# A change to a kernel

A Trainium2 kernel in Tile. Each change is traced through the code before it is run; then its result is given, and at the end why.

## The inputs

From the reference program:

~~~python
kernel_name = 'mk_sandwich_d1_jaxref_r8_07be8e'
~~~

The reference program's inputs, by name, type and shape:

~~~text
L0_attn_hidden_states: float32 [8, 512, 128]
L0_attn_Wq: float32 [256, 128]
L0_attn_Wk: float32 [256, 128]
L0_attn_Wv: float32 [1024, 128]
L0_attn_Wo: float32 [128, 1024]
L0_attn_g_weight: float32 [64]
L0_ffn_Wqkv: float32 [6, 128, 3072]
L0_ffn_q_scale: float32 [6, 64]
L0_ffn_k_scale: float32 [6, 64]
L0_ffn_Wo: float32 [6, 1024, 128]
L0_ffn_ln_g: float32 [6, 128]
L0_ffn_ln_b: float32 [6, 128]
L0_ffn_W1: float32 [6, 128, 682]
L0_ffn_b1: float32 [6, 682]
L0_ffn_W2: float32 [6, 341, 128]
L0_ffn_b2: float32 [6, 128]
~~~

## The kernel

This version passes the check below.

~~~python
from contextlib import ExitStack
import concourse.bass as bass
import concourse.tile as tile
from concourse import mybir
from concourse._compat import with_exitstack
from concourse.masks import make_identity
F32 = mybir.dt.float32
BF16 = mybir.dt.bfloat16
AF = mybir.ActivationFunctionType
ALU = mybir.AluOpType
AX = mybir.AxisListType
PSUM = bass.MemoryType.PSUM
P = 128
DM = 128
H = 16
FD = 16
HD = 64
W = 32
NEG = -(2.0**100)
EPS = 1e-5
FILL = 16
IN_STEP = 98
@with_exitstack
def sandwich_kernel(ctx: ExitStack, tc: tile.TileContext, ins: dict, out: bass.AP):
    nc = tc.nc
    x_d = ins["L0_attn_hidden_states"]
    B, N, _ = x_d.shape
    NB = N // P
    assert B >= 2
    DEPTH = ins["L0_ffn_Wqkv"].shape[0]
    INNER = H * HD
    DI = ins["L0_ffn_W2"].shape[1]
    CH = [(c, min(P, DI - c)) for c in range(0, DI, P)]
    NCH = len(CH)
    const = ctx.enter_context(tc.tile_pool(name="const", bufs=1))
    ident = const.tile([P, P], F32, tag="ident", name="ident")
    make_identity(nc, ident)
    identb = const.tile([P, P], BF16, tag="identb", name="identb")
    nc.vector.tensor_copy(identb, ident)
    eps = const.tile([P, 1], F32, tag="eps", name="eps")
    nc.vector.memset(eps, EPS)
    dram = ctx.enter_context(tc.tile_pool(name="dram", bufs=1, space=bass.MemoryType.DRAM))
    x1 = [dram.tile([P, NB, DM], F32, tag=f"x1_{b}", name=f"x1_{b}") for b in range(B)]
    state = [const.tile([P, N + 1], F32, tag=f"state_{b}", name=f"state_{b}") for b in range(B)]
    for b in range(B):
        nc.vector.memset(state[b][HD:P, 0:1], 0.0)
    NV = 3 * DEPTH + 2 * NCH * DEPTH
    vec = const.tile([P, NV + 1], F32, tag="vec", name="vec")
    g_c, b_c, b2_c = (vec[:, i * DEPTH : (i + 1) * DEPTH] for i in range(3))
    b1_c = vec[:, 3 * DEPTH : NV].rearrange("p (c l) -> p c l", l=DEPTH)
    gw = vec[:, NV : NV + 1]
    mask = const.tile([P, 2 * W], BF16, tag="mask", name="mask")
    mask0 = const.tile([P, 2 * W], BF16, tag="mask0", name="mask0")
    each = const.tile([2 * W, P], BF16, tag="each", name="each")
    for a in range(2):
        for w in range(4):
            nc.vector.tensor_copy(
                each[W * a : W * (a + 1), W * w : W * (w + 1)], ident[W * a : W * (a + 1), W * a : W * (a + 1)]
            )
    def transposed(ps, src, rows, cols):
        nc.tensor.transpose(ps[:cols, :rows], src, ident[:rows, :rows])
    tables, exps, divisions, copies, pcopies, maxima = [], [], [], [], [], []
    def log_and_exp(behind):
        ld = nc.scalar.preload_act_table_set("natural_log_exp_and_others")
        if behind is not None:
            issue_behind(ld, behind)
        tables.append(ld)
    def gelu_only():
        ld = nc.scalar.preload_act_table_set("gelu_and_others")
        issue_behind(ld, pcopies[-1])
        issue_behind(ld, exps[-1])
        tables.append(ld)
    def issue_behind(later, earlier):
        tc.add_manual_dep(
            later.ins, earlier.ins.name,
            mybir.DependencyInfo(mybir.DependencyClass.NoSync, mybir.DependencyReason.DATA),
            reason="order on an engine",
        )
    def inverse_root(dst, src, bias=0.0):
        ln = nc.scalar.activation(dst, src, AF.Ln, bias=bias)
        issue_behind(ln, tables[-1])
        exps.append(nc.scalar.activation(dst, dst, AF.Exp, scale=-0.5))
    def layer_norm(pool, dst, src, nb, by_log=False, later=False):
        st = pool.tile([P, nb, 6], F32, tag="ln_st", name="ln_st")
        mv = pool.tile([P, nb, 2], F32, tag="ln_mv", name="ln_mv")
        rs = pool.tile([P, nb], F32, tag="ln_rs", name="ln_rs")
        for j in range(nb):
            nc.vector.bn_stats(st[:, j, :], src[:, j, :])
        for j in range(nb):
            nc.vector.bn_aggr(mv[:, j, :], st[:, j, :])
        if by_log:
            inverse_root(rs, mv[:, :, 1], eps)
        else:
            nc.vector.tensor_scalar(rs, mv[:, :, 1], EPS, None, ALU.add)
            nc.scalar.activation(rs, rs, AF.Sqrt)
            nc.vector.reciprocal(rs, rs)
        def last(behind=None):
            for j in range(nb):
                t = nc.vector.tensor_scalar(
                    dst[:, j, :], src[:, j, :], mv[:, j, 0:1], rs[:, j : j + 1], ALU.subtract, ALU.mult
                )
                if behind is not None:
                    issue_behind(t, behind)
        if later:
            return last
        last()
    psum = ctx.enter_context(tc.tile_pool(name="psum", bufs=2, space=PSUM))
    wl = ctx.enter_context(tc.tile_pool(name="wl", bufs=2))
    f2 = ctx.enter_context(tc.tile_pool(name="f2", bufs=2))
    f3 = ctx.enter_context(tc.tile_pool(name="f3", bufs=3))
    f1 = ctx.enter_context(tc.tile_pool(name="f1", bufs=1))
    HF = HD // 2
    NP = H // 2
    NQ = H // 4
    xin = {}
    def load_x(b):
        t = f2.tile([P, NP, W + P], F32, tag="kT", name=f"xin_{b}")
        xin[b] = t.rearrange("p a b -> p (a b)")[:, : NB * DM].rearrange("p (n d) -> p n d", d=DM)
        nc.sync.dma_start(xin[b], x_d[b].rearrange("(n p) d -> p n d", p=P))
    tw = wl.tile([P, 3, 2, 512], F32, tag="wqkv", name="tw")
    a_w = ins["attn_w"].rearrange("p (t s c) -> p t s c", t=3, s=2)
    nc.sync.dma_start(tw[:, 0], a_w[:, 0])
    load_x(0)
    nc.sync.dma_start(tw[:, 1], a_w[:, 1])
    nc.sync.dma_start(tw[:, 2], a_w[:, 2])
    nc.sync.dma_start(vec, ins["vectors"])
    wqk = tw[:, 0]
    wvT = tw[:, 1].rearrange("p s c -> p (s c)")
    woT = tw[:, 2].rearrange("p s (c d) -> p (s c) d", d=DM)
    keep = const.tile([P, P], F32, tag="keep", name="keep")
    nc.gpsimd.memset(keep, 1.0)
    nc.gpsimd.affine_select(
        out=keep, in_=keep, compare_op=ALU.is_ge, fill=0.0, base=0, pattern=[[1, P]], channel_multiplier=-1,
    )
    same = const.tile([P, P], F32, tag="same", name="same")
    nc.vector.memset(same, 0.0)
    for a in range(2):
        nc.vector.memset(same[HD * a : HD * (a + 1), HD * a : HD * (a + 1)], 1.0)
    eps4 = const.tile([P, 1], F32, tag="eps4", name="eps4")
    nc.vector.memset(eps4, 4.0 * EPS)
    t = f3.tile([P, 2, 512], F32, tag="v0", name="tri")
    tri = t.rearrange("p a b -> p (a b)")[:, : 2 * P].rearrange("p (a b) -> p a b", b=P)
    nc.gpsimd.memset(tri, 0.0)
    nc.gpsimd.affine_select(
        out=tri[:, 0, :], in_=tri[:, 0, :], compare_op=ALU.is_ge, fill=NEG,
        base=0, pattern=[[1, P]], channel_multiplier=-1,
    )
    nc.gpsimd.affine_select(
        out=tri[:, 1, :], in_=tri[:, 1, :], compare_op=ALU.is_ge, fill=NEG,
        base=0, pattern=[[-1, P]], channel_multiplier=1,
    )
    for qd in range(4):
        r = slice(qd * W, (qd + 1) * W)
        nc.vector.tensor_copy(mask[r].rearrange("p (s j) -> p s j", s=2), tri[r, :, r])
    nc.vector.tensor_copy(mask0, mask)
    nc.vector.memset(mask0[0:W, 0:W], NEG)
    NG = NQ * B
    bt = [dict() for _ in range(B)]
    gr = [dict() for _ in range(NG)]
    def norm_in(b):
        if b + 1 < B:
            load_x(b + 1)
        bt[b]["xl"] = xl = f1.tile([P, NB, DM], F32, tag="xn", name=f"xl_{b}")
        layer_norm(f2, xl, xin.pop(b), NB, by_log=True)
    def in_by_features(b):
        xl = bt[b].pop("xl")
        ps = psum.tile([P, NB, P], F32, tag="tr", name="tr")
        for j in range(NB):
            transposed(ps[:, j, :], xl[:, j, :], P, P)
        bt[b]["xlT"] = xlT = f2.tile([P, N], F32, tag="ge", name=f"xlT_{b}")
        nc.scalar.copy(xlT, ps.rearrange("p a b -> p (a b)"))
        cb = f2.tile([P, NB], F32, tag="cb", name=f"cb_{b}")
        nc.vector.memset(cb[:, 0:1], 0.0)
        nc.vector.tensor_reduce(cb[:, 1:NB], ps[:, : NB - 1, :], AX.X, ALU.add)
        for j in range(2, NB):
            nc.vector.tensor_tensor(cb[:, j : j + 1], cb[:, j : j + 1], cb[:, j - 1 : j], ALU.add)
        bt[b]["cb"] = cb
    def sums_before(b):
        ps = psum.tile([P, NP, NB], F32, tag="tr", name="vs")
        for c in range(NP):
            nc.tensor.matmul(ps[:, c, :], wvT[:, c * P : (c + 1) * P], bt[b]["cb"], start=True, stop=True)
        bt[b]["vs"] = vs = f2.tile([P, NP, NB], F32, tag="vs", name=f"vs_{b}")
        nc.vector.tensor_copy(vs, ps)
    def project_qk(G):
        b, g = divmod(G, NQ)
        gr[G]["qk"] = qk = f2.tile([P, 2, N], F32, tag="pe", name=f"tqk_{G}")
        for s in range(2):
            ps = psum.tile([P, N], F32, tag="tr", name="qk")
            nc.tensor.matmul(ps, wqk[:, s, g * P : (g + 1) * P], bt[b]["xlT"], start=True, stop=True)
            nc.scalar.copy(qk[:, s], ps)
    def project_v(G):
        b, g = divmod(G, NQ)
        gr[G]["v"] = v = f3.tile([P, NB, 4 * HD], F32, tag="v0", name=f"tv_{G}")
        for j0 in range(0, NB, 2):
            ps = psum.tile([P, 2, 4 * HD], F32, tag="tr", name="vv")
            for j in range(2):
                nc.tensor.matmul(
                    ps[:, j], bt[b]["xlT"][:, (j0 + j) * P : (j0 + j + 1) * P],
                    wvT[:, g * 4 * HD : (g + 1) * 4 * HD], start=True, stop=True,
                )
            nc.vector.tensor_copy(v[:, j0 : j0 + 2], ps)
    STEPS = [[0], [1], [2, 3]]
    steps = [(G, s) for G in range(NG) for s in range(len(STEPS))]
    def squares(k):
        G, s = steps[k]
        qk = gr[G]["qk"]
        sc = [psum.tile([P, 2, N], F32, tag="mm", name="sc") for _ in range(2)]
        at_, places = 0, []
        for m in STEPS[s]:
            n = N - m * P
            for h in range(4):
                r = slice(32 * h, 32 * h + 32)
                nc.tensor.matmul(
                    sc[h // 2][:, h % 2, at_ : at_ + n],
                    qk[r, 1, m * P : (m + 1) * P], qk[r, 0, m * P :], start=True, stop=True,
                    skip_group_check=True,
                )
            places.append((m, at_, n))
            at_ += n
        am = f2.tile([P, 4, 512], F32, tag=("qk", "v2")[k % 2], name="am")
        for i in range(2):
            nc.scalar.activation(
                am[:, 2 * i : 2 * i + 2, :at_], sc[i][:, :, :at_], AF.Square, bias=1.0, scale=0.25
            )
        for m, o, n in places:
            nc.vector.scalar_tensor_tensor(
                am[:, :, o : o + P], am[:, :, o : o + P], 1.0,
                keep.unsqueeze(1).to_broadcast([P, 4, P]), ALU.add, ALU.mult,
            )
        gr[G]["am", s] = am, places
    def weigh(k):
        G, s = steps[k]
        b, g = divmod(G, NQ)
        if s == 0:
            gr[G]["y"] = psum.tile([P, 2, N], F32, tag="s", name="y", bufs=1)
        y, v = gr[G]["y"], gr[G]["v"]
        am, places = gr[G].pop(("am", s))
        for m, o, n in places:
            for h in range(4):
                r = slice(HD * (h % 2), HD * (h % 2 + 1))
                nc.tensor.matmul(
                    y[r, h // 2, m * P :], v[:, m, h * HD : (h + 1) * HD], am[:, h, o : o + n],
                    start=(m == 0), stop=(m == NB - 1), skip_group_check=True,
                )
        if s == len(STEPS) - 1:
            yT = f2.tile([P, 2, NB, P], F32, tag="sq", name="yT")
            with tc.high_priority():
                for i in range(2):
                    nc.vector.tensor_tensor(
                        yT[:, i], y[:, i].rearrange("p (n m) -> p n m", m=P),
                        bt[b]["vs"][:, 2 * g + i, :].unsqueeze(2).to_broadcast([P, NB, P]), ALU.add,
                    )
            ysq = f2.tile([P, 2, N], F32, tag="t1", name="ysq")
            nc.scalar.activation(ysq, yT.rearrange("p a n m -> p a (n m)"), AF.Square)
            gr[G]["yT"], gr[G]["ysq"] = yT, ysq
    def head_norm(G):
        yT, ysq = gr[G].pop("yT"), gr[G].pop("ysq")
        rs = f2.tile([P, 2, N], F32, tag="t2", name="rs")
        for i in range(2):
            ps = psum.tile([P, N], F32, tag="tr", name="ms")
            nc.tensor.matmul(ps, same, ysq[:, i], start=True, stop=True)
            ln = nc.scalar.activation(rs[:, i], ps, AF.Ln, bias=eps4, scale=1.0 / HD)
            issue_behind(ln, tables[-1])
        exps.append(nc.scalar.activation(rs, rs, AF.Exp, scale=-0.5))
        gr[G]["yn"] = yn = f1.tile([P, 2, N], F32, tag=("qT", "pT", "on", "oT")[G % NQ], name="yn")
        nc.vector.scalar_tensor_tensor(
            yn.rearrange("p a n -> p (a n)"), yT.rearrange("p a n m -> p (a n m)"), gw,
            rs.rearrange("p a n -> p (a n)"), ALU.mult, ALU.mult,
        )
    def attn_out(b):
        po = psum.tile([P, NB, DM], F32, tag="tr", name="po")
        for nb in range(NB):
            for c in range(NP):
                nc.tensor.matmul(
                    po[:, nb, :], gr[NQ * b + c // 2]["yn"][:, c % 2, nb * P : (nb + 1) * P], woT[:, c, :],
                    start=(c == 0), stop=(c == NP - 1),
                )
        xr = f1.tile([P, NB, DM], F32, tag="xr", name="xr")
        nc.sync.dma_start(xr, x_d[b].rearrange("(n p) d -> p n d", p=P))
        t = f1.tile([P, NCH, N], F32, tag="gT", name="ao")
        ao = t[:, 0].rearrange("p (n d) -> p n d", d=DM)
        layer_norm(f2, ao, po, NB, by_log=True)
        nc.gpsimd.tensor_tensor(xr, xr, ao, ALU.add)
        nc.sync.dma_start(x1[b], xr)
        t = f1.tile([P, N], F32, tag="xnT", name="xs")
        bt[b]["xs"] = xs = t.rearrange("p (n d) -> p n d", d=DM)
        layer_norm(f2, xs, xr, NB, by_log=True)
    def to_state(b):
        xs = bt[b].pop("xs")
        ps = psum.tile([P, NB, P], F32, tag="tr", name="tr")
        for j in range(NB):
            transposed(ps[:, j, :], xs[:, j, :], P, P)
        pf = ps.rearrange("p a b -> p (a b)")
        for a in range(2):
            r = slice(HD * a, HD * (a + 1))
            nc.vector.tensor_copy(state[b][r, a : N + a], pf[r])
    def slot(k):
        G, ph = divmod(k, len(STEPS))
        b, g = divmod(G, NQ)
        if k < len(steps):
            squares(k)
        if ph == 0 and 0 <= G - 2 < NG:
            head_norm(G - 2)
        if ph == 1 and G + 1 < NG:
            project_qk(G + 1)
        if ph == 2 and G + 1 < NG:
            project_v(G + 1)
        if g == 0 and ph == 1 and b + 1 < B:
            norm_in(b + 1)
        if g == 1 and ph == 0 and b + 1 < B:
            in_by_features(b + 1)
        if g == 1 and ph == 1 and b + 1 < B:
            sums_before(b + 1)
        if g == 1 and ph == 2 and b >= 1 and k < len(steps):
            attn_out(b - 1)
        if g == 2 and ph == 2 and b >= 1 and k < len(steps):
            to_state(b - 1)
        if 0 <= k - 2 < len(steps):
            weigh(k - 2)
    rot = const.tile([P, 4, NB, HD], F32, tag="rot", name="rot")
    nc.sync.dma_start(rot, ins["rotary"].rearrange("k (n p) d -> p k n d", p=P))
    qks = const.tile([P, 2, DEPTH, HD], F32, tag="qks", name="qks")
    for s, nm in enumerate(("q_scale", "k_scale")):
        nc.sync.dma_start(
            qks[:, s].rearrange("p l d -> p (l d)"),
            ins[f"L0_ffn_{nm}"].rearrange("l d -> (l d)").partition_broadcast(P),
        )
    def load_layer(l):
        wqkv = wl.tile([P, 3, 2, 512], F32, tag="wqkv", name=f"wqkv_{l}")
        nc.sync.dma_start(
            wqkv, ins["L0_ffn_Wqkv"][l].rearrange("p (t s c) -> p t s c", t=3, s=2)
        )
        wo = wl.tile([P, NP, DM], F32, tag="wo", name=f"wo_{l}")
        nc.sync.dma_start(wo, ins["L0_ffn_Wo"][l].rearrange("(c p) d -> p c d", p=P))
        w1 = wl.tile([P, 2 * DI], F32, tag="w1", name=f"w1_{l}")
        nc.sync.dma_start(w1, ins["L0_ffn_W1"][l])
        w2 = wl.tile([P, NCH, DM], F32, tag="w2", name=f"w2_{l}")
        for c, (c0, cn) in enumerate(CH):
            nc.sync.dma_start(w2[:cn, c, :], ins["L0_ffn_W2"][l, c0 : c0 + cn, :])
        tab = wl.tile([P, 4, NB, HD], F32, tag="tab", name=f"tab_{l}")
        for s in range(2):
            sc = qks[:, s, l, :]
            nc.gpsimd.tensor_tensor(
                tab[:, 2 * s], rot[:, 2 * s], sc.unsqueeze(1).to_broadcast([P, NB, HD]), ALU.mult
            )
            for a, o in ((0, HF), (HF, 0)):
                nc.gpsimd.tensor_tensor(
                    tab[:, 2 * s + 1, :, a : a + HF],
                    rot[:, 2 * s + 1, :, a : a + HF],
                    sc[:, o : o + HF].unsqueeze(1).to_broadcast([P, NB, HF]),
                    ALU.mult,
                )
        return dict(wqkv=wqkv, wo=wo, w1=w1, w2=w2, tab=tab)
    def proj(u, s):
        L, b, j = u["L"], u["b"], u["j"]
        wqkv, tab = L["wqkv"], L["tab"]
        lhs = state[b][:, j * P : (j + 1) * P]
        if s == 0:
            u["ss"] = f2.tile([P, 2, H], F32, tag="ss", name="ss")
            u["qk"] = f2.tile([P, 2, H, 2, HF], F32, tag="qk", name="qk")
        ss, qk = u["ss"], u["qk"]
        ps = psum.tile([P, 2, H, HF], F32, tag="mm", name="mm")
        for a in range(2):
            nc.tensor.matmul(
                ps[:, a].rearrange("p h d -> p (h d)"), lhs, wqkv[:, s, a, :], start=True, stop=True
            )
        sq = f2.tile([P, H, 2, HF], F32, tag="sq", name="sq")
        t1 = f2.tile([P, 2, H, HF], F32, tag="t1", name="t1")
        t2 = f2.tile([P, 2, H, HF], F32, tag="t2", name="t2")
        def turned():
            nc.vector.tensor_tensor(
                t2, ps[:, ::-1],
                tab[:, 2 * s + 1, j, :].rearrange("p (a d) -> p a d", a=2).unsqueeze(2)
                .to_broadcast([P, 2, H, HF]),
                ALU.mult,
            )
        def straight():
            nc.vector.tensor_tensor(
                t1, ps,
                tab[:, 2 * s, j, :].rearrange("p (a d) -> p a d", a=2).unsqueeze(2)
                .to_broadcast([P, 2, H, HF]),
                ALU.mult,
            )
        def squared(a):
            nc.scalar.activation(sq[:, :, a, :], ps[:, a], AF.Square)
        turned()
        straight()
        squared(0)
        squared(1)
        u["sq", s] = sq
        nc.gpsimd.tensor_tensor(qk[:, s].rearrange("p h a d -> p a h d"), t1, t2, ALU.add)
    def sum_squares(u, s):
        su = nc.vector.tensor_reduce(
            u["ss"][:, s], u["sq", s].rearrange("p h a d -> p h (a d)"), AX.X, ALU.add
        )
        if divisions:
            issue_behind(su, divisions[-1])
    def unit_length(u):
        ss, qk = u["ss"], u["qk"]
        inverse_root(ss, ss)
        nc.gpsimd.tensor_scalar(ss, ss, 1e12, None, ALU.min)
        for i in range(2):
            t = qk[:, i].rearrange("p h a d -> p h (a d)")
            nc.gpsimd.tensor_tensor(
                t, t, ss[:, i, :].unsqueeze(2).to_broadcast([P, H, HD]), ALU.mult
            )
    def values(u):
        L, b, j = u["L"], u["b"], u["j"]
        lhs = state[b][:, j * P : (j + 1) * P]
        v0 = f3.tile([P, 2, 512], F32, tag="v0", name="v0")
        ps = psum.tile([P, 2, 512], F32, tag="mm", name="mm")
        for p in range(2):
            nc.tensor.matmul(ps[:, p, :], lhs, L["wqkv"][:, 2, p, :], start=True, stop=True)
        u["v0"], u["v0ps"] = v0, ps
    def spread(u):
        j, v0 = u["j"], u["v0"]
        cp = nc.scalar.copy(v0, u.pop("v0ps"))
        if copies:
            issue_behind(cp, copies[-1])
        v2 = f2.tile([P, 4, 512], F32, tag="v2", name="v2")
        for p in range(2):
            if j == 0:
                nc.gpsimd.memset(v2[HD * p : HD * p + W, 0, :], 0.0)
            else:
                nc.sync.dma_start(v2[HD * p : HD * p + W, 0, :], u["B"]["v0"][P - W : P, p, :])
            nc.sync.dma_start(v2[HD * p + W : HD * (p + 1), 0, :], v0[0:W, p, :])
            for w in range(1, 4):
                nc.sync.dma_start(
                    v2[HD * p : HD * (p + 1), w, :], v0[W * (w - 1) : W * (w + 1), p, :]
                )
        u["B"]["v0"] = v0
        u["v2"] = v2
    def by_features(u, c, which=(0, 1)):
        j, qk, B_ = u["j"], u["qk"], u["B"]
        if c == 0:
            u["qT"] = f1.tile([P, NP, P], F32, tag="qT", name="qT")
            if j == 0:
                B_["kT"] = f2.tile([P, NP, W + P], F32, tag="kT", name="kT")
                nc.gpsimd.memset(B_["kT"][:, :, :W], 0.0)
            u["kT"] = B_["kT"]
        for s in which if isinstance(which, tuple) else (which,):
            ps = psum.tile([P, 4, P], F32, tag="tr", name="tr")
            for i in range(4):
                h0 = 2 * (c + i)
                transposed(ps[:, i, :], qk[:, s, h0 : h0 + 2].rearrange("p h a d -> p (h a d)"), P, P)
            dst = u["qT"][:, c : c + 4, :] if s == 0 else u["kT"][:, c : c + 4, W:]
            with tc.high_priority():
                copies.append(nc.scalar.copy(dst, ps))
        if c == NP - 4 and s == 1 and j < NB - 1:
            B_["kT"] = f2.tile([P, NP, W + P], F32, tag="kT", name="kT")
            nc.gpsimd.tensor_copy(B_["kT"][:, :, :W], u["kT"][:, :, P:])
    def scores(u):
        qT, kT = u["qT"], u["kT"]
        sp = psum.tile([P, 2, NP, 2 * W], F32, tag="s", name="sp", bufs=1)
        for p in range(2):
            r = slice(W * p, W * (p + 1))
            lhs, mk = (identb, mask0) if u["j"] == 0 else (each[r], mask[r])
            nc.tensor.matmul(
                sp[:, p], lhs, mk.unsqueeze(1).to_broadcast([lhs.shape[0], NP, 2 * W]),
                start=True, stop=False, skip_group_check=True,
            )
        for pair in range(NP):
            for w in range(4):
                for p in range(2):
                    nc.tensor.matmul(
                        sp[W * w : W * (w + 1), p, pair, :],
                        qT[HD * p : HD * (p + 1), pair, W * w : W * (w + 1)],
                        kT[HD * p : HD * (p + 1), pair, W * w : W * (w + 2)],
                        start=False, stop=True, skip_group_check=True,
                    )
        mx = f2.tile([P, 2, NP], F32, tag="mx", name="mx")
        with tc.high_priority():
            maxima.append(nc.vector.tensor_reduce(mx, sp, AX.X, ALU.max, negate=True))
        pe = f2.tile([P, NP, 2, 2 * W], F32, tag="pe", name="pe")
        for pair in range(NP):
            for p in range(2):
                ex = nc.scalar.activation(
                    pe[:, pair, p, :], sp[:, p, pair, :], AF.Exp, bias=mx[:, p, pair : pair + 1]
                )
                issue_behind(ex, tables[-1])
        exps.append(ex)
        su = f2.tile([P, NP, 2], F32, tag="su", name="su")
        nc.vector.tensor_reduce(su, pe, AX.X, ALU.add)
        nc.vector.reciprocal(su, su)
        u["pe"], u["su"] = pe, su
    def by_keys(u):
        pe = u["pe"]
        u["pT"] = pT = f1.tile([P, NP, P], F32, tag="pT", name="pT")
        for c in range(0, NP, 4):
            ps = psum.tile([P, 4, P], F32, tag="tr", name="tr")
            for i in range(4):
                transposed(ps[:, i, :], pe[:, c + i].rearrange("p a k -> p (a k)"), P, P)
            with tc.high_priority():
                pcopies.append(nc.scalar.copy(pT[:, c : c + 4, :], ps))
    def weigh_values(u):
        v2, pT, su = u["v2"], u["pT"], u["su"]
        po = psum.tile([P, 2, NP, HD], F32, tag="s", name="po", bufs=1)
        for pair in range(NP):
            for w in range(4):
                for p in range(2):
                    r = slice(HD * p, HD * (p + 1))
                    nc.tensor.matmul(
                        po[W * w : W * (w + 1), p, pair, :],
                        pT[r, pair, W * w : W * (w + 1)],
                        v2[r, w, HD * pair : HD * (pair + 1)],
                        start=True, stop=True,
                    )
        u["on"] = on = f1.tile([P, NP, 2, HD], F32, tag="on", name="on")
        with tc.high_priority():
            dv = nc.vector.tensor_tensor(
                on.rearrange("t c p d -> t p c d"), po,
                su.rearrange("t c p -> t p c").unsqueeze(3).to_broadcast([P, 2, NP, HD]), ALU.mult,
            )
        divisions.append(dv)
    def out_by_features(u):
        on = u["on"]
        u["oT"] = oT = f1.tile([P, NP, P], F32, tag="oT", name="oT")
        for c in range(0, NP, 4):
            ps = psum.tile([P, 4, P], F32, tag="tr", name="tr")
            for i in range(4):
                transposed(ps[:, i, :], on[:, c + i].rearrange("p a d -> p (a d)"), P, P)
            with tc.high_priority():
                nc.scalar.copy(oT[:, c : c + 4, :], ps)
    def out_project(u):
        L, b, j, oT = u["L"], u["b"], u["j"], u["oT"]
        py = psum.tile([P, P], F32, tag="s", name="py", bufs=1)
        for c in range(NP):
            nc.tensor.matmul(py, L["wo"][:, c, :], oT[:, c, :], start=(c == 0), stop=(c == NP - 1))
        for a in range(2):
            r = slice(HD * a, HD * (a + 1))
            sl = state[b][r, j * P + a : (j + 1) * P + a]
            with tc.high_priority():
                nc.vector.tensor_tensor(sl, py[r], sl, ALU.add)
    def feed_norm(u):
        b = u["b"]
        ps = psum.tile([P, NB, P], F32, tag="mm", name="nx")
        for j in range(NB):
            transposed(ps[:, j, :], state[b][:, j * P : (j + 1) * P], P, P)
        u["xn"] = xn = f1.tile([P, NB, DM], F32, tag="xn", name="xn")
        u["normed"] = layer_norm(f2, xn, ps, NB, by_log=True, later=True)
    def feed_normed(u):
        u.pop("normed")(maxima[-1])
    def feed_hidden(u, c):
        L, l, xnT, gT = u["L"], u["l"], u["xnT"], u["gT"]
        w1 = L["w1"]
        c0, cn = CH[c]
        pg = psum.tile([P, 2, N], F32, tag="mm", name="mm")
        nc.tensor.matmul(pg[:cn, 0], w1[:, DI + c0 : DI + c0 + cn], xnT, start=True, stop=True)
        nc.tensor.addr_align(FILL, offset=FILL // 2)
        nc.tensor.matmul(pg[:cn, 1], w1[:, c0 : c0 + cn], xnT, start=True, stop=True)
        if c < NCH - 1:
            nc.tensor.addr_align(FILL, offset=FILL // 2)
        ge = f2.tile([P, N], F32, tag="ge", name="ge")
        gelu = nc.scalar.activation(ge[:cn], pg[:cn, 0], AF.Gelu, bias=b1_c[:cn, NCH + c, l : l + 1])
        with tc.high_priority():
            nc.vector.scalar_tensor_tensor(
                gT[:cn, c, :], pg[:cn, 1], b1_c[:cn, c, l : l + 1], ge[:cn], ALU.add, ALU.mult
            )
        issue_behind(gelu, tables[-1])
        if c == NCH - 1:
            log_and_exp(gelu)
    def feed_first(u):
        l, xn = u["l"], u["xn"]
        ps = psum.tile([P, NB, P], F32, tag="tr", name="tr")
        for j in range(NB):
            transposed(ps[:, j, :], xn[:, j, :], P, P)
        u["xnT"] = xnT = f1.tile([P, N], F32, tag="xnT", name="xnT")
        with tc.high_priority():
            nc.vector.tensor_scalar(
                xnT, ps.rearrange("p a b -> p (a b)"), g_c[:, l : l + 1], b_c[:, l : l + 1], ALU.mult, ALU.add
            )
    def feed_middle(u):
        u["gT"] = f1.tile([P, NCH, N], F32, tag="gT", name="gT")
        for c in range(NCH):
            feed_hidden(u, c)
    def feed_last(u):
        L, l, b, gT = u["L"], u["l"], u["b"], u["gT"]
        py = psum.tile([P, N], F32, tag="mm", name="py")
        for c, (c0, cn) in enumerate(CH):
            nc.tensor.matmul(
                py, L["w2"][:cn, c, :], gT[:cn, c, :], start=(c == 0), stop=(c == NCH - 1)
            )
        last = l == DEPTH - 1
        if last:
            u["fs"] = fs = f1.tile([P, N], F32, tag="fs", name="fs")
        for a in range(2):
            r = slice(HD * a, HD * (a + 1))
            sl = state[b][r, a : N + a]
            nc.vector.scalar_tensor_tensor(
                fs[r] if last else sl, py[r], b2_c[r, l : l + 1], sl, ALU.add, ALU.add
            )
    def out_by_tokens(u):
        fs = u["fs"]
        u["out"] = ps = psum.tile([P, NB, P], F32, tag="tr", name="tr")
        for j in range(NB):
            transposed(ps[:, j, :], fs[:, j * P : (j + 1) * P], P, P)
        if u["b"] < B - 1:
            u["out"] = fo = f1.tile([P, NB, DM], F32, tag="fo", name="fo")
            nc.scalar.copy(fo, ps)
    def store(u):
        b, src = u["b"], u["out"]
        fo = src if b < B - 1 else f1.tile([P, NB, DM], F32, tag="fo", name="fo")
        layer_norm(f2, fo, src, NB, by_log=True)
        xr = f1.tile([P, NB, DM], F32, tag="xr", name="xr")
        nc.sync.dma_start(xr, x1[b])
        nc.gpsimd.tensor_tensor(fo, fo, xr, ALU.add)
        nc.sync.dma_start(out[b].rearrange("(n p) d -> p n d", p=P), fo)
    log_and_exp(None)
    units = []
    for l in range(DEPTH):
        for b in range(B):
            whole = {}
            units += [dict(l=l, b=b, j=j, B=whole) for j in range(NB)]
    layers = {}
    def at(t, lag, step, *args, ends=False):
        if 0 <= t - lag < len(units) and (not ends or units[t - lag]["j"] == NB - 1):
            step(units[t - lag], *args)
    with tc.manual_schedule(engines={mybir.EngineType.PE}):
        norm_in(0)
        in_by_features(0)
        project_qk(0)
        project_v(0)
        sums_before(0)
        layers[0] = load_layer(0)
        for k in range(len(steps) + 2):
            slot(k)
        for t in range(len(units) + 7):
            if t < len(units):
                u = units[t]
                if u["l"] not in layers:
                    layers[u["l"]] = load_layer(u["l"])
                u["L"] = layers[u["l"]]
            gelus = 0 <= t - 5 < len(units) and units[t - 5]["j"] == NB - 1
            at(t, 0, proj, 0)
            at(t, 0, proj, 1)
            if t % NB == 1 and NB < t < len(units):
                nc.tensor.addr_align(128, offset=IN_STEP)
            at(t, 2, by_keys)
            if gelus:
                gelu_only()
            at(t, 3, out_project)
            if t == 0:
                head_norm(NG - 1)
            if t == 1:
                attn_out(B - 1)
            at(t, 1, by_features, 0)
            at(t, 2, weigh_values)
            at(t, 1, by_features, 4, 0)
            at(t, 0, values)
            if t == 3:
                to_state(B - 1)
            at(t, 0, sum_squares, 0)
            at(t, 0, sum_squares, 1)
            if not gelus:
                at(t, 0, unit_length)
            at(t, 1, by_features, 4, 1)
            at(t, 0, spread)
            at(t, 3, feed_norm, ends=True)
            at(t, 4, feed_first, ends=True)
            ends = 9 + NB * B * (DEPTH - 1) <= t < len(units) + 5
            if ends:
                at(t, 9, out_by_tokens, ends=True)
            at(t, 5, feed_middle, ends=True)
            if gelus:
                at(t, 0, unit_length)
            if ends:
                at(t, 9, store, ends=True)
            at(t, 6, feed_last, ends=True)
            at(t, 1, scores)
            if t == len(units) + 5:
                at(t, 6, out_by_tokens)
                at(t, 6, store)
            at(t, 3, feed_normed, ends=True)
            at(t, 2, out_by_features)
def _rotary(n):
    import numpy as np
    f = np.float32
    half = np.arange(0, HD, 2, dtype=f)
    inv_freq = f(1.0) / f(10000.0) ** (half / f(HD))
    t = np.arange(n, dtype=f)
    ang = t[:, None] * inv_freq[None, :]
    base = (half + f(0.4 * HD)) / f(1.4 * HD)
    power = (t - f(n // 2)) / f(W // 2)
    scale = base[None, :] ** power[:, None]
    scale = np.concatenate([scale, scale], -1)
    cos = np.concatenate([np.cos(ang), np.cos(ang)], -1)
    sin = np.concatenate([-np.sin(ang), np.sin(ang)], -1)
    inv = f(1.0) / scale
    return np.stack([f(8.0) * cos * scale, f(8.0) * sin * scale, cos * inv, sin * inv]).astype(f)
def _vectors(given):
    import numpy as np
    cols = [given[f"L0_ffn_{nm}"].T for nm in ("ln_g", "ln_b", "b2")]
    b1 = given["L0_ffn_b1"]
    di = b1.shape[1] // 2
    for s in range(2):
        for c in range(0, di, P):
            n = min(P, di - c)
            part = np.zeros((P, b1.shape[0]), np.float32)
            part[:n] = b1[:, s * di + c : s * di + c + n].T
            cols.append(part)
    cols.append(np.tile(given["L0_attn_g_weight"], 2)[:, None])
    return np.ascontiguousarray(np.concatenate(cols, 1))
def _attn_weights(given):
    import numpy as np
    parts = []
    for nm in ("Wq", "Wk"):
        w = given[f"L0_attn_{nm}"].reshape(H, FD, DM)
        parts.append(np.pad(w, ((0, 0), (0, FD), (0, 0))).reshape(2 * FD * H, DM).T)
    parts.append(given["L0_attn_Wv"].T)
    parts.append(given["L0_attn_Wo"].T.reshape(H // 2, P, DM).transpose(1, 0, 2).reshape(P, H // 2 * DM))
    return np.ascontiguousarray(np.concatenate(parts, 1))
_INS = [
    "L0_attn_hidden_states", "L0_attn_Wq", "L0_attn_Wk", "L0_attn_Wv", "L0_attn_Wo", "L0_attn_g_weight",
    "L0_ffn_Wqkv", "L0_ffn_q_scale", "L0_ffn_k_scale", "L0_ffn_Wo", "L0_ffn_ln_g", "L0_ffn_ln_b",
    "L0_ffn_W1", "L0_ffn_b1", "L0_ffn_W2", "L0_ffn_b2",
]
def kernel(**inputs):
    import numpy as np
    import concourse.bacc as bacc
    from concourse.bass_utils import run_bass_kernel_spmd
    nc = bacc.Bacc("TRN2", target_bir_lowering=False, num_devices=1)
    given = {name: np.ascontiguousarray(inputs[name]) for name in _INS}
    w = given["L0_ffn_Wqkv"]
    d, m, _ = w.shape
    w = w.reshape(d, m, 3, H * HD)
    wq = w[:, :, :2].reshape(d, m, 2, H, 2, HD // 2).transpose(0, 1, 2, 4, 3, 5).reshape(d, m, 2, H * HD)
    wv = w[:, :, 2:].reshape(d, m, 1, H // 2, 2, HD).transpose(0, 1, 2, 4, 3, 5).reshape(d, m, 1, H * HD)
    given["L0_ffn_Wqkv"] = np.ascontiguousarray(np.concatenate([wq, wv], 2).reshape(d, m, 3 * H * HD))
    given["rotary"] = _rotary(given["L0_attn_hidden_states"].shape[1])
    given["vectors"] = _vectors(given)
    given["attn_w"] = _attn_weights(given)
    for nm in ("attn_Wq", "attn_Wk", "attn_Wv", "attn_Wo", "attn_g_weight",
               "ffn_ln_g", "ffn_ln_b", "ffn_b1", "ffn_b2"):
        del given[f"L0_{nm}"]
    arrays, aps = {}, {}
    for name, a in given.items():
        arrays[f"in_{name}_dram"] = a
        aps[name] = nc.dram_tensor(
            f"in_{name}_dram", a.shape, mybir.dt.from_np(a.dtype), kind="ExternalInput"
        ).ap()
    shape = given["L0_attn_hidden_states"].shape
    out = nc.dram_tensor("out_0_dram", shape, F32, kind="ExternalOutput").ap()
    with tile.TileContext(nc) as tc:
        sandwich_kernel(tc, aps, out)
    r = run_bass_kernel_spmd(nc, [arrays], core_ids=[0])
    return r.results[0]["out_0_dram"]
~~~

## The check

Each version is built for the chip and then run in the instruction-level simulator with its race detector on. The run must end, and the outputs must be finite and agree with the reference within bounds. A version can fail by a data race, a semaphore race, a deadlock, NaN or inf, wrong values, a read of memory that it has not written, or a refusal by the build. The simulator fills memory that was never written with NaN and refuses most reads of bytes that still belong to an earlier tile. Tile gives a tile its slot at its first write; tiles of one tag take their slots in the order in which the code first writes them, while other ready work may be reordered; a deadlock over slots is found when the kernel is built.

## Change 1, to the kernel above

~~~diff
--- before.py
+++ after.py
@@ -88,12 +88,6 @@
             nc.vector.bn_stats(st[:, j, :], src[:, j, :])
         for j in range(nb):
             nc.vector.bn_aggr(mv[:, j, :], st[:, j, :])
-        if by_log:
-            inverse_root(rs, mv[:, :, 1], eps)
-        else:
-            nc.vector.tensor_scalar(rs, mv[:, :, 1], EPS, None, ALU.add)
-            nc.scalar.activation(rs, rs, AF.Sqrt)
-            nc.vector.reciprocal(rs, rs)
         def last(behind=None):
             for j in range(nb):
                 t = nc.vector.tensor_scalar(
@@ -101,6 +95,14 @@
                 )
                 if behind is not None:
                     issue_behind(t, behind)
+        if later == "roots":
+            return lambda: inverse_root(rs, mv[:, :, 1], eps), last
+        if by_log:
+            inverse_root(rs, mv[:, :, 1], eps)
+        else:
+            nc.vector.tensor_scalar(rs, mv[:, :, 1], EPS, None, ALU.add)
+            nc.scalar.activation(rs, rs, AF.Sqrt)
+            nc.vector.reciprocal(rs, rs)
         if later:
             return last
         last()
@@ -597,10 +599,14 @@
         if u["b"] < B - 1:
             u["out"] = fo = f1.tile([P, NB, DM], F32, tag="fo", name="fo")
             nc.scalar.copy(fo, ps)
-    def store(u):
-        b, src = u["b"], u["out"]
-        fo = src if b < B - 1 else f1.tile([P, NB, DM], F32, tag="fo", name="fo")
-        layer_norm(f2, fo, src, NB, by_log=True)
+    def out_stats(u):
+        u["fo"] = fo = u["out"] if u["b"] < B - 1 else f1.tile([P, NB, DM], F32, tag="fo", name="fo")
+        u["roots"], u["normed"] = layer_norm(f2, fo, u["out"], NB, later="roots")
+    def out_roots(u):
+        u.pop("roots")()
+    def store(u, behind=True):
+        b, fo = u["b"], u["fo"]
+        u.pop("normed")(maxima[-1] if behind else None)
         xr = f1.tile([P, NB, DM], F32, tag="xr", name="xr")
         nc.sync.dma_start(xr, x1[b])
         nc.gpsimd.tensor_tensor(fo, fo, xr, ALU.add)
@@ -658,19 +664,25 @@
             at(t, 3, feed_norm, ends=True)
             at(t, 4, feed_first, ends=True)
             ends = 9 + NB * B * (DEPTH - 1) <= t < len(units) + 5
+            after = 10 + NB * B * (DEPTH - 1) <= t < len(units) + 6
+            if after:
+                at(t, 10, out_roots, ends=True)
             if ends:
                 at(t, 9, out_by_tokens, ends=True)
+                at(t, 9, out_stats, ends=True)
             at(t, 5, feed_middle, ends=True)
             if gelus:
                 at(t, 0, unit_length)
-            if ends:
-                at(t, 9, store, ends=True)
             at(t, 6, feed_last, ends=True)
             at(t, 1, scores)
             if t == len(units) + 5:
                 at(t, 6, out_by_tokens)
-                at(t, 6, store)
+                at(t, 6, out_stats)
+                at(t, 6, out_roots)
+                at(t, 6, store, False)
             at(t, 3, feed_normed, ends=True)
+            if after:
+                at(t, 10, store, ends=True)
             at(t, 2, out_by_features)
 def _rotary(n):
     import numpy as np
~~~

### Trace

1. The diff, hunk by hunk.
- `layer_norm`: the rsqrt block moves below the definition of `last`. A new `later == "roots"` returns two closures. Tags `ln_st`, `ln_mv`, `ln_rs` (pool `f2`, two slots each).
- `store` splits into `out_stats` (bn statistics, and the `fo` handle), `out_roots` (Ln and Exp into `rs`) and `store` (normalise, load `xr`, add, DMA out). Tags `fo` and `xr` are in `f1`, `bufs=1`.
- Main loop: `after` covers lag 10. `out_roots` at lag 10 precedes `out_by_tokens`/`out_stats` at lag 9. The lag-9 `store` goes. The last-batch block at `t == len(units) + 5` calls the three new steps. A lag-10 `store` comes after `feed_normed`.

2. `layer_norm` for the old callers. With `later=False` or `True`, the comparison with "roots" is false, so the rsqrt block is issued before `last()` as before. `last` closes over `rs`, which is allocated above it. The instruction order of those calls is unchanged, so this closes.

3. The two closures. Is `rs` written before it is read? `out_roots` runs Ln from `mv[:, :, 1]` into `rs`, then Exp in place; `store` later reads `rs[:, j:j+1]`. For a batch before the last, `out_stats` is at lag 9, `out_roots` at lag 10 and `store` at lag 10 further down, so the traced order is statistics, roots, use. For the last batch the four calls stand in the same order. `u.pop("roots")` and `u.pop("normed")` find their keys, since `out_stats` sets both. The name "normed" was also used by `feed_norm`, whose entry `feed_normed` popped at lag 3, long before. Closed.

4. Trip numbers. `STEPS` with indices 0 to 3 puts NB at 4. Write n for `len(units)` = 4·B·DEPTH. Unit indices with j = 3 are n-1 (batch B-1) and n-5 (batch B-2); `assert B >= 2` guarantees the second exists in the last layer. For index n-5, lag 9 falls on t = n+4. There `ends` is 9 + 4·B·(DEPTH-1) <= n+4, that is 9 <= 4B+4, true, and n+4 < n+5, true. So `out_by_tokens` and `out_stats` of batch B-2 run at t = n+4. Lag 10 falls on t = n+5, where n+5 < n+6 holds and the lower bound is 10 <= 4B+5. So `out_roots` and `store` of batch B-2 run at t = n+5. The loop reaches n+6, so no output is skipped.

5. Activation table at `out_roots`. Does Ln at t = n+5 stand behind the right table? At t = n+4 the lag-5 unit is n-1, so `gelu_only` and then `feed_middle` run, and the last chunk calls `log_and_exp`. At t = n+5 `gelus` is false, and `tables[-1]` is the log-and-exp load. For an earlier batch, lag 10 with j = 3 gives t ≡ 1 mod 4, whereas gelus fall on t ≡ 0 mod 4. Closed by the load that `log_and_exp(gelu)` appends.

6. `issue_behind(t, maxima[-1])` in the delayed `store`. The last `scores` is at t = n, so at n+5 the edge points to an earlier traced VectorE reduce. No cycle arises from it.

7. Statistics slots. `ln_mv` of batch B-2 is held from n+4 to its `store`; `ln_mv` of batch B-1 is first written at n+5. These are two tiles over two slots, and the last `feed_norm` tile (t = n+2) is used up by `feed_normed` in the same trip. `ln_rs` is likewise two over two. Closed.

8. Tag `fo`, one slot. At t = n+4 the `out_by_tokens` of batch B-2 does `nc.scalar.copy(fo, ps)`, taking the slot; call it fo_a. At t = n+5 the code order is: `out_roots` (B-2), `feed_last` (B-1), `out_by_tokens`, `out_stats`, `out_roots`, `store(u, False)` for B-1, and only afterwards `at(t, 10, store, ends=True)` for B-2. In `out_stats` the last batch makes a new tile fo_b, and its first write is the `tensor_scalar` in `store(u, False)`. Does that write come while fo_a still has accessors to come? Yes: the normalisation, the add with `xr` and the output DMA of batch B-2 are all traced later. So fo_b needs fo_a released, and fo_a's release depends on all its accessors.

9. Does reordering dissolve this? The VectorE normalisation of fo_a is ready work and may be taken ahead of the blocked fo_b write. So `fo` alone is not yet a cycle; what else the rest of `store` needs decides it.

10. Tag `xr`, one slot. Each `store` makes a tile `xr` whose first write is `nc.sync.dma_start(xr, x1[b])`. The code writes the last batch's tile first (xr_b, from `store(u, False)`) and batch B-2's second (xr_a). Tiles of one tag are first written in code order, so xr_a cannot take the slot ahead of xr_b. The slot is free for xr_b, the earlier `xr` tiles being finished by then.
- xr_b is released only after `nc.gpsimd.tensor_tensor(fo, fo, xr, ALU.add)` for fo_b.
- That add needs fo_b written, which needs the `fo` slot, so fo_a must be released.
- fo_a is released after its output DMA, which follows the add of fo_a with xr_a.
- That add needs xr_a written, which needs the `xr` slot, so xr_b must be released.
The chain returns to its start. Moving other ready work earlier breaks no link.

11. Which values of B and DEPTH reach it? Step 4 used only B >= 2 and NB = 4; for larger B the batch before the last still lands on t = n+5. The earlier code ran the whole `store` of batch B-2 at n+4, before the last batch touched `fo` or `xr`, so its slots followed code order without a loop.

12. Remaining places. VectorE reads the last batch's statistics and source from PSUM tag `tr`, one PSUM tensor input per instruction; the Trainium skill lets VectorE read PSUM, and GpSimd touches only the SBUF tiles `fo` and `xr`. No new tag is added and no shape grows. Nothing here fails sooner.

13. Weighing. The data path is sound: `rs`, `mv` and both closures are written before use. The slot cycle between `fo` and `xr` in trip n+5 is certain on every schedule, because it rests on code order within two single-slot tags. The forecast is a deadlock over slots, found when the kernel is built.

Verdict before the run: it deadlocks (chance of passing: 3 in 100).

### Result

The version deadlocked.

~~~text
DeadlockException: Deadlock detected!
Tile xr_58412 (needed by I-58413, InstDMACopy from kernel.py::611) is waiting for a slot of tag 'xr' (without tag= or offset=, a tile's tag is its name) of pool 'f1' (bufs=1); all of that tag's slots are held by xr_58404.
Tile fo_58386 (needed by I-58400, InstTensorScalarPtr from kernel.py::93) is waiting for a slot of tag 'fo' (without tag= or offset=, a tile's tag is its name) of pool 'f1' (bufs=1); all of that tag's slots are held by fo_58334.
If the tiles on a line above must be live at the same time, raise bufs= for their tag or give some of them another tag.
  line 755, in kernel: with tile.TileContext(nc) as tc:
~~~

## Trying a fix

Step 10 found this cycle. `xr_58404` and `fo_58386` belong to the last batch, `xr_58412` and `fo_58334` to batch B-2. The repair must trace B-2's `store` before the last-batch block; moving that call keeps both single slots and the split.

~~~diff
--- before.py
+++ after.py
@@ -676,4 +676,6 @@
             at(t, 6, feed_last, ends=True)
             at(t, 1, scores)
+            if after:
+                at(t, 10, store, ends=True)
             if t == len(units) + 5:
                 at(t, 6, out_by_tokens)
@@ -682,6 +684,4 @@
                 at(t, 6, store, False)
             at(t, 3, feed_normed, ends=True)
-            if after:
-                at(t, 10, store, ends=True)
             at(t, 2, out_by_features)
 def _rotary(n):
~~~

Batch B-2 now writes and finishes with `xr` and `fo` before the last batch asks for either slot, so the waits run one way. `out_roots` still precedes `store`, and `maxima[-1]` stays behind `scores`. Lag 10 falls on trips 1 mod 4 and `feed_normed` on 2 mod 4, so they never swap. No slot or space is added. The remaining risk is a second fault in the delayed steps that the build error hid; it looks small. Chance of passing: 92 in 100.

The patched version passed the check.

The pass confirms that tracing the `store` of batch B-2 before the last-batch block removes the slot cycle; the patched version was not run on a chip. The patch cures the fault and keeps the split into `out_stats`, `out_roots` and `store`. The word "must" in the try is too strong: a second slot for `fo` or for `xr` would also break the cycle, if the memory has room for it. It gives up only placing that `store` behind the last batch's steps in the code. The printed code shows no other place that needs the same repair.

## Why change 1 failed

The rule that decides the case is that tiles of one tag are first written in code order, while other ready work may be reordered; the check states it. Before the change, the whole `store` of each batch was traced before the next batch took the single slots of `fo` and `xr` in pool `f1`. Each slot could then be released without waiting on the later batch.

On a chip. The build stops while the instructions are being ordered, so no program exists and nothing reaches a chip.

The trace in hindsight. The forecast of a deadlock was right. Steps 8 and 10 decided it, and both hold: step 8 found the single `fo` slot held, and step 10 found `xr` taken in the wrong order.

Step 12 is false where it says "statistics and source from PSUM tag `tr`". Only the source `ps` is in PSUM; `mv` and `rs` are tiles of the SBUF pool `f2`. The slip does not touch the finding.

The trip numbers recount correctly: n+4 for `out_stats` and n+5 for `store` of the batch before the last. The question of step 9, whether reordering could dissolve the wait, was answered in step 10, and the stopped build agrees. The patched version passed, so in the check no second fault lay behind the deadlock.

To carry over. When a change delays a step that releases tiles, list for each tag that can run out of slots the order in which the code first writes its tiles. Then follow what each holder waits for before its release, and check that these waits do not close a cycle, also in a trip where a final special case runs. One wait of an earlier holder of one tag on a later holder of another is no deadlock unless the chain leads back.
